# Rescheduling of the pipelined transformer block: stage order on all four compute engines, projection split by token tile, activation-table pre-switching through a scratch element

A Trainium2 kernel in raw Bass, reviewed for correctness before it was run.

## The reference

~~~python
import numpy as np
import jax
import jax.numpy as jnp
def _softmax(x, axis=-1):
    return jax.nn.softmax(x, axis=axis)
def _gelu(x):
    return jax.nn.gelu(x, approximate=True)
def _silu(x):
    return jax.nn.silu(x)
def _sigmoid(x):
    return jax.nn.sigmoid(x)
def _layernorm(x, axis=-1, eps=1e-05):
    m = jnp.mean(x, axis=axis, keepdims=True)
    v = jnp.var(x, axis=axis, keepdims=True)
    return (x - m) / jnp.sqrt(v + eps)
def _scatter_add(tgt, idx, src, axis=0):
    return tgt.at[idx].add(src)
def _segment_sum(src, seg, n):
    return jax.ops.segment_sum(src, seg, n)
kernel_name = 'mk_cond_seq_d1_seqx_r4_1f72d1'
def setup_inputs(seed: int=0):
    np.random.seed(seed)
    _w = jnp.asarray
    def _rec_inputs():
        import jax
        import jax.numpy as jnp
        _rk = jax.random.key(seed)
        x = -0.0003482 + 1 * jax.random.normal(jax.random.fold_in(_rk, 1), (16, 256, 288), jnp.float32)
        _lenS = 256 - jax.random.randint(jax.random.fold_in(_rk, 7), (16,), 0, max(1, 256 // 4) + 1, jnp.int32)
        _lenS2 = 256 - jax.random.randint(jax.random.fold_in(_rk, 8), (16,), 0, max(1, 256 // 4) + 1, jnp.int32)
        cond_1152 = 0.00257642 + 1.0011 * jax.random.normal(jax.random.fold_in(_rk, 11), (16, 288), jnp.float32)
        return (x, cond_1152)
    x, cond_1152 = _rec_inputs()
    def _L0_cond_setup():
        import jax, jax.numpy as jnp
        import numpy as np
        H = 288
        NH = 16
        HD = H // NH
        MLP = int(H * 4.0)
        EPS = 1e-06
        def _ln(z, scale=None):
            m = jnp.mean(z, axis=-1, keepdims=True)
            v = jnp.mean(jnp.square(z - m), axis=-1, keepdims=True)
            y = (z - m) * jax.lax.rsqrt(v + EPS)
            if scale is not None:
                y = y * scale
            return y
        key = jax.random.key(seed)
        ks = jax.random.split(key, 16)
        B, N = (16, 256)
        x = jax.random.normal(ks[0], (B, N, H), dtype=jnp.float32)
        c = jax.random.normal(ks[1], (B, H), dtype=jnp.float32)
        def xav(k, fan_in, fan_out):
            lim = np.sqrt(6.0 / (fan_in + fan_out))
            return jax.random.uniform(k, (fan_in, fan_out), jnp.float32, -lim, lim)
        w_mod = 0.02 * jax.random.normal(ks[2], (H, 6 * H), dtype=jnp.float32)
        b_mod = 0.02 * jax.random.normal(ks[3], (6 * H,), dtype=jnp.float32)
        w_qkv = xav(ks[4], H, 3 * H)
        b_qkv = jnp.zeros((3 * H,), jnp.float32)
        g_q = jnp.ones((HD,), jnp.float32)
        g_k = jnp.ones((HD,), jnp.float32)
        w_proj = xav(ks[5], H, H)
        b_proj = jnp.zeros((H,), jnp.float32)
        w1 = xav(ks[6], H, MLP)
        b1 = jnp.zeros((MLP,), jnp.float32)
        w2 = xav(ks[7], MLP, H)
        b2 = jnp.zeros((H,), jnp.float32)
        return dict(x=x, c=c, w_mod=w_mod, b_mod=b_mod, w_qkv=w_qkv, b_qkv=b_qkv, g_q=g_q, g_k=g_k, w_proj=w_proj, b_proj=b_proj, w1=w1, b1=b1, w2=w2, b2=b2)
    _L0_cond_all = _L0_cond_setup()
    _L0_cond_in = {k: v for k, v in _L0_cond_all.items() if k in ('w_mod', 'b_mod', 'w_qkv', 'b_qkv', 'g_q', 'g_k', 'w_proj', 'b_proj', 'w1', 'b1', 'w2', 'b2')}
    del _L0_cond_all
    return {'x': x, 'cond_1152': cond_1152, 'L0_cond_w_mod': _L0_cond_in['w_mod'], 'L0_cond_b_mod': _L0_cond_in['b_mod'], 'L0_cond_w_qkv': _L0_cond_in['w_qkv'], 'L0_cond_b_qkv': _L0_cond_in['b_qkv'], 'L0_cond_g_q': _L0_cond_in['g_q'], 'L0_cond_g_k': _L0_cond_in['g_k'], 'L0_cond_w_proj': _L0_cond_in['w_proj'], 'L0_cond_b_proj': _L0_cond_in['b_proj'], 'L0_cond_w1': _L0_cond_in['w1'], 'L0_cond_b1': _L0_cond_in['b1'], 'L0_cond_w2': _L0_cond_in['w2'], 'L0_cond_b2': _L0_cond_in['b2']}
def reference(x, cond_1152, L0_cond_w_mod, L0_cond_b_mod, L0_cond_w_qkv, L0_cond_b_qkv, L0_cond_g_q, L0_cond_g_k, L0_cond_w_proj, L0_cond_b_proj, L0_cond_w1, L0_cond_b1, L0_cond_w2, L0_cond_b2):
    import jax
    import jax.numpy as jnp
    def _L0_cond_ref(x, c, w_mod, b_mod, w_qkv, b_qkv, g_q, g_k, w_proj, b_proj, w1, b1, w2, b2):
        import jax, jax.numpy as jnp
        import numpy as np
        H = 288
        NH = 16
        HD = H // NH
        MLP = int(H * 4.0)
        EPS = 1e-06
        def _ln(z, scale=None):
            m = jnp.mean(z, axis=-1, keepdims=True)
            v = jnp.mean(jnp.square(z - m), axis=-1, keepdims=True)
            y = (z - m) * jax.lax.rsqrt(v + EPS)
            if scale is not None:
                y = y * scale
            return y
        B, N, _ = x.shape
        mod = jax.nn.swish(c) @ w_mod + b_mod
        sh_msa, sc_msa, g_msa, sh_mlp, sc_mlp, g_mlp = jnp.split(mod, 6, axis=1)
        xn = _ln(x) * (1 + sc_msa[:, None, :]) + sh_msa[:, None, :]
        qkv = xn @ w_qkv + b_qkv
        qkv = qkv.reshape(B, N, 3, NH, HD).transpose(2, 0, 3, 1, 4)
        q, k, v = (qkv[0], qkv[1], qkv[2])
        q = _ln(q, g_q)
        k = _ln(k, g_k)
        attn = jax.nn.softmax(jnp.einsum('bhqd,bhkd->bhqk', q, k) * HD ** (-0.5), axis=-1)
        o = jnp.einsum('bhqk,bhkd->bhqd', attn, v)
        o = o.transpose(0, 2, 1, 3).reshape(B, N, H) @ w_proj + b_proj
        x = x + g_msa[:, None, :] * o
        xn2 = _ln(x) * (1 + sc_mlp[:, None, :]) + sh_mlp[:, None, :]
        h = jax.nn.gelu(xn2 @ w1 + b1, approximate=True)
        x = x + g_mlp[:, None, :] * (h @ w2 + b2)
        return x
    x = _L0_cond_ref(x, cond_1152, L0_cond_w_mod, L0_cond_b_mod, L0_cond_w_qkv, L0_cond_b_qkv, L0_cond_g_q, L0_cond_g_k, L0_cond_w_proj, L0_cond_b_proj, L0_cond_w1, L0_cond_b1, L0_cond_w2, L0_cond_b2)
    return x
_drawn_inputs = setup_inputs
def setup_inputs(seed=0):
    import zlib
    import numpy as np
    out = dict(_drawn_inputs(seed))
    spreads = {'L0_cond_b_qkv': (0.0, 0.376),
     'L0_cond_g_q': (1.0, 0.6),
     'L0_cond_g_k': (1.0, 0.6),
     'L0_cond_b_proj': (0.0, 0.387),
     'L0_cond_b1': (0.0, 0.515),
     'L0_cond_b2': (0.0, 0.43)}
    factors = {'L0_cond_b_mod': 5.122}
    for name, (base, spread) in spreads.items():
        noise = np.random.default_rng([zlib.crc32(name.encode()), seed]).standard_normal(out[name].shape)
        drawn = base * np.exp(spread * noise) if base else spread * noise
        out[name] = jnp.asarray(drawn.astype(out[name].dtype))
    for name, factor in factors.items():
        out[name] = (out[name] * factor).astype(out[name].dtype)
    return out
~~~

## The kernel before

This version passed the check below.

Parts that the change does not touch are left out, as marked.

~~~python
import concourse.bass as bass
from concourse import mybir
from contextlib import ExitStack
F32 = mybir.dt.float32
F32R = mybir.dt.float32r
F16 = mybir.dt.float16
I32 = mybir.dt.int32
ALU = mybir.AluOpType
ACT = mybir.ActivationFunctionType
AX = mybir.AxisListType
BATCH, TOK, HID = 16, 256, 288
NH, HD, MLP = 16, 18, 1152
P = 128
TT = TOK // P
REST = HID - 2 * P
MT = MLP // P
QUADS = NH // 4
GROUPS = 2 * QUADS
MAXIMA = 2 * GROUPS
HALF = (3 * HID) // 2
VH = HID // 2
SLOT = 64
MROW = 3 * HD
EPS = 1e-6
RSQRT_SEED = float(0x5F3759DF)
CB = 96
CK = CB + 2
WIDE = 2 * P + CB
def cond_block_kernel(nc, x, cond, w_mod, b_mod, w_qkv, b_qkv, g_q, g_k, w_proj, b_proj, w1, b1, w2, b2, out):
    ctx = ExitStack()
    with ctx:
        def sb(name, shape, dt=F32):
            return ctx.enter_context(nc.sbuf_tensor(name, shape, dt))
        def sem(name):
            return ctx.enter_context(nc.semaphore(name))
        gates_dram = nc.dram_tensor("gates_scratch", [BATCH, 2, HID], F32).ap()
        bias_dram = nc.dram_tensor("bias_scratch", [BATCH, 2, 3 * HID], F32).ap()
# ... lines 38 to 40 left out
        wp_hi = sb("wp_hi", [P, 2, HID], F32R)
        wp_lo = sb("wp_lo", [P, 2, HID], F32R)
        wp_c = sb("wp_c", [P, HID], F32R)
        w1_hi = sb("w1_hi", [P, 2, MLP], F32R)
        w1_lo = sb("w1_lo", [P, 2, MLP], F32R)
# ... lines 46 to 63 left out
        v = sb("v", [P, TT, NH, 32])
        ot_c = sb("ot_c", [P, TOK], F32R)
        ps_s0 = ctx.enter_context(nc.psum_tensor("ps_s0", [P, 1024], F32))
        ps_s1 = ctx.enter_context(nc.psum_tensor("ps_s1", [P, 1024], F32))
        ps_o = ctx.enter_context(nc.psum_tensor("ps_o", [P, 1024], F32))
        ps_m = ctx.enter_context(nc.psum_tensor("ps_m", [P, 1024], F32))
        ps_s = (ps_s0, ps_s1)
        (x_a_in, bias_rows_in, sc1_in, x_b_in, gate1_in, sc2_in, gate2_in, bias2_in, x1_moved, out_stored,
         max_rows_in) = [sem(n) for n in (
             "x_a_in", "bias_rows_in", "sc1_in", "x_b_in", "gate1_in", "sc2_in", "gate2_in", "bias2_in",
             "x1_moved", "out_stored", "max_rows_in")]
        (ln1_stats, ln1_var, ln1_eps, ln1_rstd, xhat_ready, x_turned, xt_hi_kept, xt_lo_kept, qkv_done, squared,
         raw_kept, ssq_ready, newton, factor_ready, qk_normed, qk_hi_kept, qk_lo_kept, qk_turned, qk_kept,
         max_scores, max_done, max_split, max_turned, max_kept,
         v_spread) = [sem(n) for n in (
             "ln1_stats", "ln1_var", "ln1_eps", "ln1_rstd", "xhat_ready", "x_turned", "xt_hi_kept", "xt_lo_kept",
             "qkv_done", "squared", "raw_kept", "ssq_ready", "newton", "factor_ready", "qk_normed", "qk_hi_kept",
             "qk_lo_kept", "qk_turned", "qk_kept", "max_scores", "max_done", "max_split", "max_turned", "max_kept",
             "v_spread")]
        (scores_done, exps_done, pv_done, oT_kept, o_back, recip_ready, o_normed, o_turned, ot_hi_kept, ot_lo_kept,
         projected, gated1_ready, x1_ready, ln2_stats, ln2_var, ln2_eps, ln2_rstd, xhat2_ready, ln2_turned,
         lt_hi_kept, lt_lo_kept) = [sem(n) for n in (
             "scores_done", "exps_done", "pv_done", "oT_kept", "o_back", "recip_ready", "o_normed", "o_turned",
             "ot_hi_kept", "ot_lo_kept", "projected", "gated1_ready", "x1_ready", "ln2_stats", "ln2_var", "ln2_eps",
             "ln2_rstd", "xhat2_ready", "ln2_turned", "lt_hi_kept", "lt_lo_kept")]
        (up_done, gelu_done, g_hi_kept, g_lo_kept, down_done, gated2_ready, y_ready) = [sem(n) for n in (
            "up_done", "gelu_done", "g_hi_kept", "g_lo_kept", "down_done", "gated2_ready", "y_ready")]
        NEWTON = 11
        with ExitStack() as prep:
            def tmp(name, shape, dt=F32):
                return prep.enter_context(nc.sbuf_tensor(name, shape, dt))
            def tsem(name):
                return prep.enter_context(nc.semaphore(name))
            wm = tmp("wm", [P, 3, 2 * HID])
            wqs = tmp("wqs", [P, 3, 3 * HID])
            c_in = tmp("c_in", [BATCH, HID])
            c_e = tmp("c_e", [BATCH, HID])
            c_r = tmp("c_r", [BATCH, HID])
            c_s = tmp("c_s", [BATCH, HID])
            cT = tmp("cT", [P, 3, BATCH])
# ... lines 104 to 132 left out
            with nc.Block() as block:
                @block.sync
                def _(sp):
                    sp.dma_start(c_in[:, :], cond).then_inc(c_loaded, 16)
                    for part in range(3):
                        if part:
                            sp.wait_ge(mod_done, 2 * part)
                        cols = slice(part * 2 * HID, (part + 1) * 2 * HID)
                        sp.dma_start(wm[:, 0:2, :], w_mod[0:2 * P, cols].rearrange("(k p) n -> p k n", p=P)).then_inc(wm_in, 16)
                        sp.dma_start(wm[0:REST, 2, :], w_mod[2 * P:HID, cols]).then_inc(wm_in, 16)
# ... lines 143 to 156 left out
                def _(act):
# ... lines 158 to 164 left out
                    act.dma_start(b_rows[:, 1, :], b2.rearrange("(a n) -> a n", a=1)).then_inc(small_in, 16)
                    act.dma_start(b1_cols[:, :], b1.rearrange("(m p) -> p m", p=P), allow_slow_non_contiguous=True).then_inc(small_in, 16)
                    act.dma_start(wp_raw[:, 0:2, :], w_proj[0:2 * P, :].rearrange("(k p) n -> p k n", p=P)).then_inc(wp_in, 16)
                    for r in range(3):
                        act.dma_start(wp_raw[r * REST:(r + 1) * REST, 2, :], w_proj[2 * P:HID, :]).then_inc(wp_in, 16)
                    act.dma_start(w2_raw[:, :, :], w2.rearrange("(m p) n -> p m n", p=P)).then_inc(w2_in, 16)
                    act.wait_ge(c_loaded, 16)
                    act.activation(c_e[:, :], c_in[:, :], ACT.Exp, scale=-1.0).then_inc(silu_e, 1)
                    for n in range(6):
                        act.wait_ge(mod_done, n + 1)
# ... lines 175 to 179 left out
                    act.wait_ge(wp_in, 64)
                    act.activation(wp_hi[:, :, :], wp_raw[:, 0:2, :], ACT.Copy).then_inc(split_hi, 1)
                    act.activation(wp_c[0:CB, :], wp_raw[0:CB, 2, :], ACT.Copy).then_inc(split_hi, 1)
                    act.wait_ge(w2_in, 16)
                    act.activation(w2_hi[:, :, :], w2_raw[:, :, :], ACT.Copy).then_inc(split_hi, 1)
                    act.wait_ge(rows_hi, 1)
                    act.wait_ge(rows_lo, 1)
                    act.dma_start(wp_c[CB:CB + 1, :].bitcast(F32), b_hi[:, 0, :].bitcast(F32)).then_inc(rows_in, 16)
                    act.dma_start(wp_c[CB + 1:CK, :].bitcast(F32), b_lo[:, 0, :].bitcast(F32)).then_inc(rows_in, 16)
                    act.dma_start(w2_b[0:1, :].bitcast(F32), b_hi[:, 1, :].bitcast(F32)).then_inc(rows_in, 16)
                    act.dma_start(w2_b[1:2, :].bitcast(F32), b_lo[:, 1, :].bitcast(F32)).then_inc(rows_in, 16)
# ... lines 191 to 210 left out
                def _(dve):
# ... lines 212 to 259 left out
                    dve.tensor_tensor(w1_lo[:, 1, :], w1_raw[:, 1, :], w1_hi[:, 1, :].bitcast(F32), ALU.subtract).then_inc(split_lo, 1)
                    dve.tensor_tensor(wp_lo[:, :, :], wp_raw[:, 0:2, :], wp_hi[:, :, :].bitcast(F32), ALU.subtract).then_inc(split_lo, 1)
                    dve.tensor_tensor(w2_lo[:, :, :], w2_raw[:, :, :], w2_hi[:, :, :].bitcast(F32), ALU.subtract).then_inc(split_lo, 1)
                    dve.tensor_copy(b_hi[:, :, :], b_rows[:, :, :]).then_inc(rows_hi, 1)
# ... lines 264 to 267 left out
                    dve.wait_ge(gains, 1)
                    dve.tensor_reduce(gmax[:, 0:1], gprod[:, :], AX.X, ALU.max, apply_absolute_value=True).then_inc(gains, 1)
                    dve.wait_ge(gains, 2)
                    dve.tensor_scalar_max(gmax[:, 1:2], gmax[:, 0:1], 1e-30).then_inc(gains, 1)
# ... lines 272 to 311 left out
                def _(pe):
# ... lines 313 to 332 left out
                    for s, chunk in enumerate((0, 3, 1, 4)):
                        for k, w in ((0, P), (1, P), (2, REST)):
                            src = mod[:, chunk * HID + k * P:chunk * HID + k * P + w]
                            if k == 2 and s >= 2:
                                src, w = sc_rest[:, s - 2, :], CB
                            col = 64 + (s * 3 + k) * BATCH
# ... lines 339 to 342 left out
                    for half in range(2):
                        cols = slice(half * HALF, (half + 1) * HALF)
                        dst = ps_o[0:BATCH, 512 * half:512 * half + HALF]
                        for k, rows in ((0, P), (1, P), (2, REST)):
                            pe.matmul(dst, shT[0:rows, 0, k, :], wqs[0:rows, k, cols], start=(k == 0), stop=False)
                        mm = pe.matmul(dst, ones_row[:, :], bq_row[:, cols], start=False, stop=True)
                    mm.then_inc(brow_done, 1)
                    pe.wait_ge(w1_in, 64)
                    for m in range(MT):
                        cols = slice(m * P, (m + 1) * P)
                        for k, rows in ((0, P), (1, P), (2, REST)):
                            w = w1_raw[:, k, cols] if k < 2 else w1_rawc[0:REST, cols]
                            mm = pe.matmul(ps_s1[:, m * BATCH:(m + 1) * BATCH], w, shT[0:rows, 1, k, :], start=(k == 0), stop=(k == 2))
                    mm.then_inc(b2_done, 1)
        x_a = sb("x_a", [P, TT, HID])
        waited = sb("waited", [P, 1])
        stats = sb("stats", [P, TT, 6])
        moments = sb("moments", [P, TT, 2])
        var_eps = sb("var_eps", [P, TT])
        rstd = sb("rstd", [P, TT])
        xhat = sb("xhat", [P, TT, WIDE])
        xt_hi = sb("xt_hi", [P, 2, TOK], F32R)
        xt_lo = sb("xt_lo", [P, 2, TOK], F32R)
        qkv_raw = sb("qkv_raw", [P, TT, 2, HALF])
        squares = sb("squares", [P, TT, 2 * HID])
        ssq = sb("ssq", [P, TT, 2 * NH])
        qk_var = sb("qk_var", [P, TT, 2 * NH])
        qk_r = sb("qk_r", [P, TT, 2 * NH])
        qk_tmp = sb("qk_tmp", [P, TT, 2 * NH])
# ... lines 372 to 382 left out
        o_n = sb("o_n", [P, TT, WIDE])
        ot_hi = sb("ot_hi", [P, 2, TOK], F32R)
        ot_lo = sb("ot_lo", [P, 2, TOK], F32R)
        gated1 = sb("gated1", [P, TT, HID])
        x1_new = sb("x1_new", [P, TT, HID])
        stats2 = sb("stats2", [P, TT, 6])
        moments2 = sb("moments2", [P, TT, 2])
        var_eps2 = sb("var_eps2", [P, TT])
        rstd2 = sb("rstd2", [P, TT])
        xhat2 = sb("xhat2", [P, TT, WIDE])
        lt_hi = sb("lt_hi", [P, 2, TOK], F32R)
# ... lines 394 to 403 left out
        def reuse(eng, semaphore, per_sequence, n):
            if not (isinstance(n, int) and n == 0):
                eng.wait_ge(semaphore, per_sequence * n)
        def iterations(eng, body):
# ... lines 408 to 417 left out
        with nc.Block() as block:
            @block.sync
            def _(sp):
                def body(q, a, b, c, d):
                    if q is not None:
                        reuse(sp, xhat_ready, 4, q)
                        sp.dma_start(x_a[:, :, :], x_t[q]).then_inc(x_a_in, 16)
                        reuse(sp, xt_hi_kept, 3, q)
                        reuse(sp, xt_lo_kept, 3, q)
                        sp.dma_start(sc1[:, :], columns[:, q, 0:3]).then_inc(sc1_in, 16)
                        reuse(sp, qkv_done, 2, q)
                        sp.dma_start(wq_c[CB:CK, :, :].bitcast(F32), bias_dram[q].rearrange("r (c n) -> r c n", c=2)).then_inc(bias_rows_in, 16)
                    if d is not None:
                        reuse(sp, gated2_ready, 2, d)
# ... lines 432 to 446 left out
                    if c is not None:
                        sp.wait_ge(x1_ready, 2 * (c + 1))
                        sp.dma_start(x1_c[:, :, :], x1_new[:, :, :]).then_inc(x1_moved, 16)
                    if a is not None:
                        sp.wait_ge(max_kept, a + 1)
# ... lines 452 to 457 left out
            def _(pe):
# ... lines 459 to 495 left out
                def turn_x(q, b):
                    pe.wait_ge(xhat_ready, 4 * (q + 1))
                    reuse(pe, raw_kept, 2, q)
                    if b is not None:
                        pe.wait_ge(oT_kept, 2 * (b + 1))
                    turn(xhat, ps_o).then_inc(x_turned, 1)
                def qkv(q, t, half):
                    if t == 0 and half == 0:
# ... lines 504 to 510 left out
                    for k in range(2):
                        pe.matmul(dst, xt_hi[:, k, tok], wq_hi[:, k, half, :], start=(k == 0), stop=False)
                        pe.matmul(dst, xt_hi[:, k, tok], wq_lo[:, k, half, :], start=False, stop=False)
                        pe.matmul(dst, xt_lo[:, k, tok], wq_hi[:, k, half, :], start=False, stop=False)
                    mm = pe.matmul(dst, xt_c[0:CK, tok], wq_c[0:CK, half, :], start=False, stop=True)
                    if half == 1:
                        mm.then_inc(qkv_done, 1)
# ... lines 518 to 528 left out
                def maxima(a, first, last):
                    for u in range(first, last):
# ... lines 531 to 536 left out
                        for jj in range(2):
                            j = 2 * quad + jj
                            mm = pe.matmul(ps_s1[:, 512 * parity + jj * TOK:512 * parity + (jj + 1) * TOK],
                                           qT[at:at + MROW, j, qt * P:(qt + 1) * P], kT[at:at + MROW, j, :], start=True, stop=True)
                        mm.then_inc(max_scores, 1)
                def turn_max(a):
# ... lines 543 to 548 left out
                def turn_o_back(a, b):
                    pe.wait_ge(oT_kept, 2 * (b + 1))
                    pe.wait_ge(exps_done, GROUPS * (b + 1))
                    if a is not None:
                        pe.wait_ge(qk_kept, 4 * a + 2)
                    for t in range(TT):
                        for quad in range(QUADS):
                            mm = pe.transpose(ps_s0[:, t * 512 + quad * P:t * 512 + (quad + 1) * P],
                                              oT[:, quad * TOK + t * P:quad * TOK + (t + 1) * P], ident[:, :])
                        mm.then_inc(o_back, 1)
                def turn_o(b):
                    pe.wait_ge(o_normed, 3 * (b + 1))
                    turn(o_n, ps_s0).then_inc(o_turned, 1)
                def project(b):
                    pe.wait_ge(ot_hi_kept, 2 * (b + 1))
                    pe.wait_ge(ot_lo_kept, 2 * (b + 1))
                    for t in range(TT):
                        tok = slice(t * P, (t + 1) * P)
                        dst = ps_s0[:, 512 * t:512 * t + HID]
                        for k in range(2):
                            pe.matmul(dst, ot_hi[:, k, tok], wp_hi[:, k, :], start=(k == 0), stop=False)
                            pe.matmul(dst, ot_hi[:, k, tok], wp_lo[:, k, :], start=False, stop=False)
                            pe.matmul(dst, ot_lo[:, k, tok], wp_hi[:, k, :], start=False, stop=False)
                        pe.matmul(dst, ot_c[0:CK, tok], wp_c[0:CK, :], start=False, stop=True).then_inc(projected, 1)
                def turn_ln2(c):
                    pe.wait_ge(xhat2_ready, 4 * (c + 1))
                    reuse(pe, gated2_ready, 2, c)
                    turn(xhat2, ps_m).then_inc(ln2_turned, 1)
                def mlp_up(c, m):
                    if m == 0:
                        pe.wait_ge(lt_hi_kept, 3 * (c + 1))
                        pe.wait_ge(lt_lo_kept, 3 * (c + 1))
                    if m >= 2:
                        pe.wait_ge(gelu_done, MT * c + m - 1)
                    dst = ps_m[:, 512 * (m % 2):512 * (m % 2) + TOK]
                    cols = slice(m * P, (m + 1) * P)
                    for k in range(2):
                        pe.matmul(dst, w1_hi[:, k, cols], lt_hi[:, k, :], start=(k == 0), stop=False)
                        pe.matmul(dst, w1_hi[:, k, cols], lt_lo[:, k, :], start=False, stop=False)
                        pe.matmul(dst, w1_lo[:, k, cols], lt_hi[:, k, :], start=False, stop=False)
                    pe.matmul(dst, w1_c[0:CB, cols], lt_c[0:CB, :], start=False, stop=True).then_inc(up_done, 1)
                def mlp_down(c, first, last):
                    for n in range(first, last):
                        t, r = n // (3 * MT + 1), n % (3 * MT + 1)
                        dst = ps_m[:, 512 * t:512 * t + HID]
                        tok = slice(t * P, (t + 1) * P)
                        if r == 0:
                            if t == 0:
                                pe.wait_ge(gelu_done, MT * (c + 1))
                            pe.matmul(dst, ones2[:, :], w2_b[:, :], start=True, stop=False)
                            continue
                        m, part = (r - 1) // 3, (r - 1) % 3
                        if t == 0 and part == 0:
                            pe.wait_ge(g_hi_kept, MT * c + m + 1)
                        if t == 0 and part == 2:
                            pe.wait_ge(g_lo_kept, MT * c + m + 1)
                        g = g_lo if part == 2 else g_hi
                        w = w2_lo if part == 1 else w2_hi
                        mm = pe.matmul(dst, g[:, m, tok], w[:, m, :], start=False, stop=(r == 3 * MT))
                        if r == 3 * MT:
                            mm.then_inc(down_done, 1)
                PIECE = 2 * (3 * MT + 1) // GROUPS
                def body(q, a, b, c, d):
                    Q, A, B, C, D = (n is not None for n in (q, a, b, c, d))
                    def filler(g):
                        if D:
                            mlp_down(d, g * PIECE, (g + 1) * PIECE)
                    def up(first, last):
                        if C:
                            for m in range(first, last):
                                mlp_up(c, m)
                    def max_of(first, last):
                        if A:
                            maxima(a, first, last)
# ... lines 623 to 632 left out
                        turn_qk(a, b, 1)
                    if C:
                        turn_ln2(c)
                    if B:
                        turn_o_back(a, b)
                    if Q:
                        qkv(q, 0, 0)
                        qkv(q, 0, 1)
                    max_of(0, 2)
                    up(0, 2)
                    if B:
                        turn_o(b)
                    max_of(2, 3)
                    up(2, 3)
                    max_of(3, 4)
                    if Q:
                        qkv(q, 1, 0)
                    max_of(4, 6)
                    if B:
                        project(b)
                    max_of(6, 8)
                    if Q:
                        qkv(q, 1, 1)
                    max_of(8, 10)
                    up(3, 4)
                    max_of(10, 12)
                    up(4, 5)
                    max_of(12, 16)
                    up(5, 6)
                    if A:
                        turn_max(a)
                    up(6, 9)
                iterations(pe, body)
            @block.scalar
            def _(act):
                def exps(b, g):
                    act.wait_ge(scores_done, GROUPS * b + g + 1)
                    if g >= 2:
                        act.wait_ge(pv_done, GROUPS * b + g - 1)
                    act.activation(probs[:, g % 2, :], ps_s[g % 2][:, :], ACT.Exp, scale=score_scale[:, 0:1]).then_inc(exps_done, 1)
                def keep_oT(b, half):
                    act.wait_ge(pv_done, GROUPS * b + 4 * half + 4)
# ... lines 675 to 684 left out
                def keep_o_hi(b):
                    act.wait_ge(o_turned, b + 1)
                    reuse(act, projected, 2, b)
                    act.activation(ot_hi[:, :, :].rearrange("p k t -> p (k t)"), ps_s0[:, 0:512], ACT.Copy).then_inc(ot_hi_kept, 1)
                    act.activation(ot_c[0:CB, :], ps_s0[0:CB, 512:512 + TOK], ACT.Copy).then_inc(ot_hi_kept, 1)
                def square(a, t):
                    act.wait_ge(raw_kept, 2 * a + t + 1)
                    reuse(act, ssq_ready, 2, a)
# ... lines 693 to 718 left out
                                   bias=bias2[:, m:m + 1]).then_inc(gelu_done, 1)
                def keep_g_hi(c, m):
                    act.wait_ge(gelu_done, MT * c + m + 1)
                    act.activation(g_hi[:, m, :], g_full[:, m, :], ACT.Copy).then_inc(g_hi_kept, 1)
                def gelus(c, first, last):
                    for m in range(first, last):
                        gelu(c, m)
                        if m > first:
                            keep_g_hi(c, m - 1)
                    keep_g_hi(c, last - 1)
                def body(q, a, b, c, d):
                    Q, A, B, C, D = (n is not None for n in (q, a, b, c, d))
                    if A:
                        square(a, 0)
                        square(a, 1)
                    for g in range(GROUPS):
                        if B:
                            exps(b, g)
                        if B and g == 5:
                            keep_oT(b, 0)
                        if A and g in (3, 5):
                            keep_qk_hi(a, g // 5)
                    if B:
                        keep_oT(b, 1)
                    if Q:
                        keep_hi(q, ps_o, x_turned, sc1_in, sc1, xt_hi, xt_c, xt_hi_kept, qkv_done, 2)
                    if C:
                        keep_hi(c, ps_m, ln2_turned, sc2_in, sc2, lt_hi, lt_c, lt_hi_kept, up_done, MT)
                    if Q:
                        keep_raw(q, 0)
                    if C:
                        gelu(c, 0)
                        gelu(c, 1)
                        keep_g_hi(c, 0)
                    if B:
                        keep_o_hi(b)
                    if C:
                        keep_g_hi(c, 1)
                        gelus(c, 2, 3)
                    if Q:
                        keep_raw(q, 1)
                    if C:
                        gelus(c, 3, 6)
                    if A:
                        keep_max(a)
                    if C:
                        gelus(c, 6, 9)
                iterations(act, body)
            @block.vector
            def _(dve):
                def moments_of(n, src_in, src_count, src, st, mo, ve, stats_sem, var_sem, eps_sem):
                    dve.wait_ge(src_in, src_count * (n + 1))
                    for t in range(TT):
                        dve.bn_stats(st[:, t, :], src[:, t, :]).then_inc(stats_sem, 1)
                    dve.wait_ge(stats_sem, 2 * (n + 1))
                    dve.memset(waited[:, :], 0.0)
                    for t in range(TT):
                        dve.bn_aggr(mo[:, t, :], st[:, t, :]).then_inc(var_sem, 1)
                    dve.wait_ge(var_sem, 2 * (n + 1))
                    dve.tensor_scalar_add(ve[:, :], mo[:, :, 1], EPS).then_inc(eps_sem, 1)
                def normalise(n, src, mo, rs, rs_ready, dst, ready, turned):
                    dve.wait_ge(rs_ready, n + 1)
                    reuse(dve, turned, 1, n)
# ... lines 782 to 787 left out
                def keep_lo(n, ps, scales, hi, lo, stacked, hi_kept, kept):
# ... lines 789 to 792 left out
                    dve.wait_ge(hi_kept, 3 * n + 3)
                    mid = slice(REST, 2 * REST)
                    dve.scalar_tensor_tensor(out=stacked[mid, :], in0=ps[mid, 512:512 + TOK], scalar=scales[mid, 2:3],
                                             in1=stacked[mid, :].bitcast(F32), op0=ALU.mult, op1=ALU.subtract).then_inc(kept, 1)
                def keep_o_lo(b):
                    dve.wait_ge(ot_hi_kept, 2 * b + 1)
                    dve.tensor_tensor(ot_lo[:, :, :].rearrange("p k t -> p (k t)"), ps_s0[:, 0:512],
                                      ot_hi[:, :, :].rearrange("p k t -> p (k t)").bitcast(F32), ALU.subtract).then_inc(ot_lo_kept, 1)
                    dve.wait_ge(ot_hi_kept, 2 * b + 2)
                    mid = slice(REST, 2 * REST)
                    dve.tensor_tensor(ot_c[mid, :], ps_s0[mid, 512:512 + TOK], ot_c[mid, :].bitcast(F32), ALU.subtract).then_inc(ot_lo_kept, 1)
                def o_over_sum(b):
                    reuse(dve, o_turned, 1, b)
                    for t in range(TT):
                        dve.wait_ge(o_back, 2 * b + t + 1)
                        heads = ps_s0[:, t * 512:(t + 1) * 512].rearrange("p (h e) -> p h e", e=32)
                        dve.reciprocal(recip[:, t, :], heads[:, :, HD]).then_inc(recip_ready, 1)
                        dve.wait_ge(recip_ready, 2 * b + t + 1)
# ... lines 811 to 842 left out
                def keep_qk(a, t, b):
                    if b is not None and t == 0:
                        dve.wait_ge(scores_done, GROUPS * (b + 1))
                    src = ps_s[t][:, :].bitcast(F16)
# ... lines 847 to 850 left out
                def row_max(a, first, last):
                    for u in range(first, last):
                        quad, qt, parity = u // 4, u // 2 % 2, u % 2
                        dve.wait_ge(max_scores, MAXIMA * a + u + 1)
                        dve.tensor_reduce(neg_max[:, qt, parity, 2 * quad:2 * quad + 2],
                                          ps_s1[:, 512 * parity:512 * (parity + 1)].rearrange("p (j n) -> p j n", j=2), AX.X, ALU.max,
                                          negate=True).then_inc(max_done, 1)
                def spread_v(a, b):
                    if b is not None:
# ... lines 860 to 867 left out
                    reuse(dve, max_turned, 1, a)
                    dve.tensor_copy(max_parts[:, :, :, 0, :], neg_max[:, :, :, :]).then_inc(max_split, 1)
                    dve.wait_ge(max_split, 2 * a + 1)
                    dve.tensor_tensor(max_parts[:, :, :, 1, :], neg_max[:, :, :, :], max_parts[:, :, :, 0, :], ALU.subtract).then_inc(max_split, 1)
                def gate(n, t, done, gate_in, src, g, dst, ready, used):
                    if t == 0:
                        dve.wait_ge(gate_in, 16 * (n + 1))
                        reuse(dve, used, 2, n)
                    dve.wait_ge(done, 2 * n + t + 1)
                    dve.tensor_tensor(dst[:, t, :], src[:, 512 * t:512 * t + HID], g[:, :], ALU.mult).then_inc(ready, 1)
                def body(q, a, b, c, d):
                    Q, A, B, C, D = (n is not None for n in (q, a, b, c, d))
                    if A:
                        sum_squares(a, 0)
                        sum_squares(a, 1)
                        rsqrt(a)
                        norm_qk(a, 0)
                        norm_qk(a, 1)
                    if Q:
                        moments_of(q, x_a_in, 16, x_a, stats, moments, var_eps, ln1_stats, ln1_var, ln1_eps)
                    if D:
                        gate(d, 0, down_done, gate2_in, ps_m, gate2, gated2, gated2_ready, y_ready)
                    if Q:
                        normalise(q, x_a, moments, rstd, ln1_rstd, xhat, xhat_ready, x_turned)
                    if C:
                        moments_of(c, x1_ready, 2, x1_new, stats2, moments2, var_eps2, ln2_stats, ln2_var, ln2_eps)
                        normalise(c, x1_new, moments2, rstd2, ln2_rstd, xhat2, xhat2_ready, ln2_turned)
                    if D:
                        gate(d, 1, down_done, gate2_in, ps_m, gate2, gated2, gated2_ready, y_ready)
                    def max_of(first, last):
                        if A:
                            row_max(a, first, last)
                    if A:
                        keep_qk(a, 0, b)
                    if Q:
                        dve.wait_ge(sc1_in, 16 * (q + 1))
                        keep_lo(q, ps_o, sc1, xt_hi, xt_lo, xt_c, xt_hi_kept, xt_lo_kept)
                    if A:
                        spread_v(a, b)
                        keep_qk(a, 1, b)
                    if C:
                        dve.wait_ge(sc2_in, 16 * (c + 1))
                        keep_lo(c, ps_m, sc2, lt_hi, lt_lo, lt_c, lt_hi_kept, lt_lo_kept)
                    if B:
                        o_over_sum(b)
                    max_of(0, 3)
                    if B:
                        keep_o_lo(b)
                    max_of(3, 16)
                    if A:
                        split_max(a)
                    if B:
                        gate(b, 0, projected, gate1_in, ps_s0, gate1, gated1, gated1_ready, x1_ready)
                        gate(b, 1, projected, gate1_in, ps_s0, gate1, gated1, gated1_ready, x1_ready)
                iterations(dve, body)
            @block.gpsimd
            def _(pool):
                def power(n, ve, eps_added, rs, ready):
                    pool.wait_ge(eps_added, n + 1)
                    pool.tensor_tensor(rs[:, :], ve[:, :], neg_half[:, :], ALU.pow).then_inc(ready, 1)
                def factor(a, t):
# ... lines 929 to 939 left out
                def add_x(b):
# ... lines 941 to 943 left out
                    for t in range(TT):
                        pool.wait_ge(gated1_ready, 2 * b + t + 1)
                        pool.tensor_tensor(x1_new[:, t, :], x_b[:, t, :], gated1[:, t, :], ALU.add).then_inc(x1_ready, 1)
                def keep_g_lo(c, m):
                    if m == 0:
                        reuse(pool, down_done, 2, c)
                    pool.wait_ge(g_hi_kept, MT * c + m + 1)
                    pool.tensor_tensor(g_lo[:, m, :], g_full[:, m, :], g_hi[:, m, :].bitcast(F32), ALU.subtract).then_inc(g_lo_kept, 1)
                def add_x1(d):
                    pool.wait_ge(x1_moved, 16 * (d + 1))
                    reuse(pool, out_stored, 16, d)
                    for t in range(TT):
                        pool.wait_ge(gated2_ready, 2 * d + t + 1)
                        pool.tensor_tensor(y[:, t, :], x1_c[:, t, :], gated2[:, t, :], ALU.add).then_inc(y_ready, 1)
                def body(q, a, b, c, d):
                    Q, A, B, C, D = (n is not None for n in (q, a, b, c, d))
                    if A:
                        factor(a, 0)
                        factor(a, 1)
                        keep_qk_lo(a, 0)
                    if Q:
                        power(q, var_eps, ln1_eps, rstd, ln1_rstd)
                    if A:
                        keep_qk_lo(a, 1)
                    if C:
                        power(c, var_eps2, ln2_eps, rstd2, ln2_rstd)
                    if D:
                        add_x1(d)
                    if C:
                        for m in range(MT):
                            keep_g_lo(c, m)
                    if B:
                        add_x(b)
                iterations(pool, body)
_INS = ['x', 'cond_1152', 'L0_cond_w_mod', 'L0_cond_b_mod', 'L0_cond_w_qkv', 'L0_cond_b_qkv', 'L0_cond_g_q',
        'L0_cond_g_k', 'L0_cond_w_proj', 'L0_cond_b_proj', 'L0_cond_w1', 'L0_cond_b1', 'L0_cond_w2', 'L0_cond_b2']
_OUT = ((BATCH, TOK, HID), 'float32')
def kernel(**inputs):
# ... lines 982 to 984 left out
    from concourse.bass_utils import run_bass_kernel_spmd as _run
    nc = _bacc.Bacc("TRN2", target_bir_lowering=False, num_devices=1)
    arrays, args = {}, []
    for name in _INS:
        a = _np.ascontiguousarray(inputs[name])
        arrays[f"in_{name}_dram"] = a
        args.append(nc.dram_tensor(f"in_{name}_dram", a.shape, _mybir.dt.from_np(a.dtype), kind="ExternalInput").ap())
    shape, dtype = _OUT
    args.append(nc.dram_tensor("out_0_dram", shape, _mybir.dt.from_np(_np.dtype(dtype)), kind="ExternalOutput").ap())
# ... lines 994 to 997 left out
~~~

## The change

The change shortens the steady-state iteration by letting each engine start on work whose inputs are already there. Layer-norm statistics and their powers come first on the Vector and Pool engines, the squares are interleaved with the first softmax exponentials, and the output projection and the second QKV tile are spread between the score-maxima matmuls. Two one-element activations on a scratch tile `warm` bring in the Gelu table and later the Exp table while ScalarE would otherwise be waiting. `warm` is zeroed once by the Vector engine, and ScalarE waits on `warm_set` before its first iteration.

~~~diff
--- before.py
+++ after.py
@@ -87,8 +87,9 @@
              "ot_hi_kept", "ot_lo_kept", "projected", "gated1_ready", "x1_ready", "ln2_stats", "ln2_var", "ln2_eps",
              "ln2_rstd", "xhat2_ready", "ln2_turned", "lt_hi_kept", "lt_lo_kept")]
         (up_done, gelu_done, g_hi_kept, g_lo_kept, down_done, gated2_ready, y_ready) = [sem(n) for n in (
             "up_done", "gelu_done", "g_hi_kept", "g_lo_kept", "down_done", "gated2_ready", "y_ready")]
+        warm_set = sem("warm_set")
         NEWTON = 11
         with ExitStack() as prep:
             def tmp(name, shape, dt=F32):
                 return prep.enter_context(nc.sbuf_tensor(name, shape, dt))
@@ -355,8 +356,9 @@
                             mm = pe.matmul(ps_s1[:, m * BATCH:(m + 1) * BATCH], w, shT[0:rows, 1, k, :], start=(k == 0), stop=(k == 2))
                     mm.then_inc(b2_done, 1)
         x_a = sb("x_a", [P, TT, HID])
         waited = sb("waited", [P, 1])
+        warm = sb("warm", [1, 1])
         stats = sb("stats", [P, TT, 6])
         moments = sb("moments", [P, TT, 2])
         var_eps = sb("var_eps", [P, TT])
         rstd = sb("rstd", [P, TT])
@@ -558,19 +560,19 @@
                         mm.then_inc(o_back, 1)
                 def turn_o(b):
                     pe.wait_ge(o_normed, 3 * (b + 1))
                     turn(o_n, ps_s0).then_inc(o_turned, 1)
-                def project(b):
-                    pe.wait_ge(ot_hi_kept, 2 * (b + 1))
-                    pe.wait_ge(ot_lo_kept, 2 * (b + 1))
-                    for t in range(TT):
-                        tok = slice(t * P, (t + 1) * P)
-                        dst = ps_s0[:, 512 * t:512 * t + HID]
-                        for k in range(2):
-                            pe.matmul(dst, ot_hi[:, k, tok], wp_hi[:, k, :], start=(k == 0), stop=False)
-                            pe.matmul(dst, ot_hi[:, k, tok], wp_lo[:, k, :], start=False, stop=False)
-                            pe.matmul(dst, ot_lo[:, k, tok], wp_hi[:, k, :], start=False, stop=False)
-                        pe.matmul(dst, ot_c[0:CK, tok], wp_c[0:CK, :], start=False, stop=True).then_inc(projected, 1)
+                def project(b, t):
+                    if t == 0:
+                        pe.wait_ge(ot_hi_kept, 2 * (b + 1))
+                        pe.wait_ge(ot_lo_kept, 2 * (b + 1))
+                    tok = slice(t * P, (t + 1) * P)
+                    dst = ps_s0[:, 512 * t:512 * t + HID]
+                    for k in range(2):
+                        pe.matmul(dst, ot_hi[:, k, tok], wp_hi[:, k, :], start=(k == 0), stop=False)
+                        pe.matmul(dst, ot_hi[:, k, tok], wp_lo[:, k, :], start=False, stop=False)
+                        pe.matmul(dst, ot_lo[:, k, tok], wp_hi[:, k, :], start=False, stop=False)
+                    pe.matmul(dst, ot_c[0:CK, tok], wp_c[0:CK, :], start=False, stop=True).then_inc(projected, 1)
                 def turn_ln2(c):
                     pe.wait_ge(xhat2_ready, 4 * (c + 1))
                     reuse(pe, gated2_ready, 2, c)
                     turn(xhat2, ps_m).then_inc(ln2_turned, 1)
@@ -641,24 +643,26 @@
                     max_of(0, 2)
                     up(0, 2)
                     if B:
                         turn_o(b)
-                    max_of(2, 3)
+                    max_of(2, 4)
                     up(2, 3)
-                    max_of(3, 4)
+                    max_of(4, 6)
                     if Q:
                         qkv(q, 1, 0)
-                    max_of(4, 6)
+                    max_of(6, 8)
                     if B:
-                        project(b)
-                    max_of(6, 8)
+                        project(b, 0)
+                    max_of(8, 10)
+                    if B:
+                        project(b, 1)
+                    max_of(10, 12)
+                    up(3, 4)
+                    max_of(12, 14)
+                    up(4, 5)
+                    max_of(14, 16)
                     if Q:
                         qkv(q, 1, 1)
-                    max_of(8, 10)
-                    up(3, 4)
-                    max_of(10, 12)
-                    up(4, 5)
-                    max_of(12, 16)
                     up(5, 6)
                     if A:
                         turn_max(a)
                     up(6, 9)
@@ -727,14 +731,13 @@
                             keep_g_hi(c, m - 1)
                     keep_g_hi(c, last - 1)
                 def body(q, a, b, c, d):
                     Q, A, B, C, D = (n is not None for n in (q, a, b, c, d))
-                    if A:
-                        square(a, 0)
-                        square(a, 1)
                     for g in range(GROUPS):
                         if B:
                             exps(b, g)
+                        if A and g < 2:
+                            square(a, g)
                         if B and g == 5:
                             keep_oT(b, 0)
                         if A and g in (3, 5):
                             keep_qk_hi(a, g // 5)
@@ -743,8 +746,10 @@
                     if Q:
                         keep_hi(q, ps_o, x_turned, sc1_in, sc1, xt_hi, xt_c, xt_hi_kept, qkv_done, 2)
                     if C:
                         keep_hi(c, ps_m, ln2_turned, sc2_in, sc2, lt_hi, lt_c, lt_hi_kept, up_done, MT)
+                    if C:
+                        act.activation(warm[:, :], warm[:, :], ACT.Gelu_apprx_tanh)
                     if Q:
                         keep_raw(q, 0)
                     if C:
                         gelu(c, 0)
@@ -753,20 +758,24 @@
                     if B:
                         keep_o_hi(b)
                     if C:
                         keep_g_hi(c, 1)
-                        gelus(c, 2, 3)
+                        gelus(c, 2, 5)
                     if Q:
                         keep_raw(q, 1)
                     if C:
-                        gelus(c, 3, 6)
+                        gelus(c, 5, 6)
                     if A:
                         keep_max(a)
                     if C:
                         gelus(c, 6, 9)
+                    if A:
+                        act.activation(warm[:, :], warm[:, :], ACT.Exp)
+                act.wait_ge(warm_set, 1)
                 iterations(act, body)
             @block.vector
             def _(dve):
+                dve.memset(warm[:, :], 0.0).then_inc(warm_set, 1)
                 def moments_of(n, src_in, src_count, src, st, mo, ve, stats_sem, var_sem, eps_sem):
                     dve.wait_ge(src_in, src_count * (n + 1))
                     for t in range(TT):
                         dve.bn_stats(st[:, t, :], src[:, t, :]).then_inc(stats_sem, 1)
@@ -876,22 +885,24 @@
                     dve.wait_ge(done, 2 * n + t + 1)
                     dve.tensor_tensor(dst[:, t, :], src[:, 512 * t:512 * t + HID], g[:, :], ALU.mult).then_inc(ready, 1)
                 def body(q, a, b, c, d):
                     Q, A, B, C, D = (n is not None for n in (q, a, b, c, d))
+                    if Q:
+                        moments_of(q, x_a_in, 16, x_a, stats, moments, var_eps, ln1_stats, ln1_var, ln1_eps)
+                    if C:
+                        moments_of(c, x1_ready, 2, x1_new, stats2, moments2, var_eps2, ln2_stats, ln2_var, ln2_eps)
                     if A:
                         sum_squares(a, 0)
                         sum_squares(a, 1)
                         rsqrt(a)
+                    if Q:
+                        normalise(q, x_a, moments, rstd, ln1_rstd, xhat, xhat_ready, x_turned)
+                    if A:
                         norm_qk(a, 0)
                         norm_qk(a, 1)
-                    if Q:
-                        moments_of(q, x_a_in, 16, x_a, stats, moments, var_eps, ln1_stats, ln1_var, ln1_eps)
                     if D:
                         gate(d, 0, down_done, gate2_in, ps_m, gate2, gated2, gated2_ready, y_ready)
-                    if Q:
-                        normalise(q, x_a, moments, rstd, ln1_rstd, xhat, xhat_ready, x_turned)
-                    if C:
-                        moments_of(c, x1_ready, 2, x1_new, stats2, moments2, var_eps2, ln2_stats, ln2_var, ln2_eps)
+                    if C:
                         normalise(c, x1_new, moments2, rstd2, ln2_rstd, xhat2, xhat2_ready, ln2_turned)
                     if D:
                         gate(d, 1, down_done, gate2_in, ps_m, gate2, gated2, gated2_ready, y_ready)
                     def max_of(first, last):
@@ -909,12 +920,12 @@
                         dve.wait_ge(sc2_in, 16 * (c + 1))
                         keep_lo(c, ps_m, sc2, lt_hi, lt_lo, lt_c, lt_hi_kept, lt_lo_kept)
                     if B:
                         o_over_sum(b)
-                    max_of(0, 3)
+                    max_of(0, 4)
                     if B:
                         keep_o_lo(b)
-                    max_of(3, 16)
+                    max_of(4, 16)
                     if A:
                         split_max(a)
                     if B:
                         gate(b, 0, projected, gate1_in, ps_s0, gate1, gated1, gated1_ready, x1_ready)
@@ -956,18 +967,17 @@
                         pool.wait_ge(gated2_ready, 2 * d + t + 1)
                         pool.tensor_tensor(y[:, t, :], x1_c[:, t, :], gated2[:, t, :], ALU.add).then_inc(y_ready, 1)
                 def body(q, a, b, c, d):
                     Q, A, B, C, D = (n is not None for n in (q, a, b, c, d))
+                    if Q:
+                        power(q, var_eps, ln1_eps, rstd, ln1_rstd)
+                    if C:
+                        power(c, var_eps2, ln2_eps, rstd2, ln2_rstd)
                     if A:
                         factor(a, 0)
                         factor(a, 1)
                         keep_qk_lo(a, 0)
-                    if Q:
-                        power(q, var_eps, ln1_eps, rstd, ln1_rstd)
-                    if A:
                         keep_qk_lo(a, 1)
-                    if C:
-                        power(c, var_eps2, ln2_eps, rstd2, ln2_rstd)
                     if D:
                         add_x1(d)
                     if C:
                         for m in range(MT):
~~~

## The check

The check is the build for the chip, then a run in the instruction-level simulator with its race detector on. The run must end, and the outputs must be finite and agree with the reference within bounds. The ways it can end:

A. it passes
B. a data race: two accesses to the same memory (SBUF, PSUM or DRAM) that nothing orders, a PSUM bank conflict among them
C. a semaphore race: a wait that different increments can meet, or an increment or clear that is not ordered with a wait and can change what the wait sees
D. deadlock or hang: instructions wait on each other for ever, whether the build finds the cycle, the simulator stops, or the run times out
E. NaN or inf turns up in an output or on the way
F. wrong values: finite, but they differ from the reference by more than the check allows
G. a read of memory that was never written or still holds another tile's data, or an access out of bounds
H. the build refuses the kernel: no space, an operand or instruction that the hardware rules do not allow, or a check of the builder such as low-precision accumulation
I. the chip stops the program with an error

## The review, before the run

**PE against DVE, maxima and projection.** PE now runs maxima 0–1, `turn_o`, 2–3, 4–5, `qkv(q,1,0)`, 6–7, `project(b,0)`. DVE runs `o_over_sum`, row maxima 0–3, `keep_o_lo`, then 4–15. With two parities, maximum 5 needs row maximum 3, which precedes `keep_o_lo`. Maximum 6 needs row maximum 4, behind `keep_o_lo`, which waits on ACT `keep_o_hi`. That needs `turn_o` and `up(0,2)`, both already issued on PE. There is no cycle.

**Split projection.** `project(b, 0)` still waits for all of `ot_hi_kept` and `ot_lo_kept`, so both halves of `ps_s0` have been read before it writes. `project(b, 1)` follows in program order. `projected` still rises by 2 per sequence, and gate 0 reads a different bank from the one tile 1 writes.

**MLP against `keep_raw(q, 1)`.** ACT now runs gelus 2–4 before `keep_raw(q, 1)`.
- `up(3)` needs gelu 1 and `up(4)` needs gelu 2. Both `up` calls precede `qkv(q,1,1)` on PE, so gelus 3 and 4 can finish.
- `up(5)` needs gelu 3, `up(7)` needs gelu 5, and `up(8)` needs gelu 6, which follows `keep_max`. `turn_max` precedes `up(6)`. This is safe.
- Next-iteration writes to `ps_o` follow an `exps` that sits behind `keep_raw` in ACT order.

**Squares.** `square(a, g)` runs for g = 0 and 1 whether or not B holds. It waits on `raw_kept` from the previous iteration. `keep_qk_hi` at g = 3 comes after both squares, so DVE's `sum_squares` can finish.

**DVE and Pool order.** DVE runs both `moments_of` calls, then `rsqrt`, then `normalise(q)`. Pool runs `power(q)`, `power(c)`, then `factor`. The orders agree. `x1_ready` for c comes from the previous iteration's `add_x`, and `x_a` depends on the previous `normalise`. `var_eps` and `var_eps2` are rewritten only after the earlier `normalise` has waited for its power.

**`warm`, ordering.** `dve.memset(warm[:, :], 0.0).then_inc(warm_set, 1)` meets `act.wait_ge(warm_set, 1)` once, outside the loop, so there is no uninitialised read. Later accesses are all on ACT. Between any two of them ACT waits on work that follows the earlier one, such as `gelu_done`, or `pv_done` after `exps_done`. One extra semaphore and four bytes per partition should fit.

**`warm`, values.** This place deserves the least trust. Both activations are in place:
`act.activation(warm[:, :], warm[:, :], ACT.Gelu_apprx_tanh)` and `act.activation(warm[:, :], warm[:, :], ACT.Exp)`. The memset happens once, so the element carries over between iterations and Exp is applied to its own result sixteen times. Taking one iteration of lag per stage:
- first A iteration: exp(0) = 1
- second: exp(1) = 2.718
- third, with C active: gelu ≈ 2.71, exp ≈ 15
- fourth: gelu ≈ 15, exp ≈ 3.3e6
- fifth: exp(3.3e6) overflows fp32 (limit about 88.7) to +inf

Gelu is close to the identity for large positive inputs, so it does not pull the value back. A different lag moves the overflow by an iteration at most. From there the element stays non-finite.

Nothing reads `warm` into the result, so the output would still be right. What decides is whether the simulator rejects a non-finite value written by an instruction. A simulator that uses NaN to mark unwritten memory plausibly checks values along the way. A separate destination column, with the input kept at zero, would have avoided the growth.

**Numerics.** No arithmetic on the real data changed. Accumulation order within each PSUM group is the same.

Chances: A 31%, B 5%, C 2%, D 4%, E 53%, F 1%, G 1%, H 3%, I 0%.

Forecast: E.

## The result

The version produced NaN or inf.

~~~text
NonfiniteError: dt.float32@warm_set:[[1, 1], [1, 1]]_acted has 1 nonfinite elements, 100%
~~~

## The repair

A later version passed the same check. Against the failing version:

~~~diff
--- before.py
+++ after.py
@@ -352,18 +352,19 @@
                     for m in range(MT):
                         cols = slice(m * P, (m + 1) * P)
                         for k, rows in ((0, P), (1, P), (2, REST)):
                             w = w1_raw[:, k, cols] if k < 2 else w1_rawc[0:REST, cols]
                             mm = pe.matmul(ps_s1[:, m * BATCH:(m + 1) * BATCH], w, shT[0:rows, 1, k, :], start=(k == 0), stop=(k == 2))
                     mm.then_inc(b2_done, 1)
         x_a = sb("x_a", [P, TT, HID])
         waited = sb("waited", [P, 1])
         warm = sb("warm", [1, 1])
+        unused = sb("unused", [1, 1])
         stats = sb("stats", [P, TT, 6])
         moments = sb("moments", [P, TT, 2])
         var_eps = sb("var_eps", [P, TT])
         rstd = sb("rstd", [P, TT])
         xhat = sb("xhat", [P, TT, WIDE])
         xt_hi = sb("xt_hi", [P, 2, TOK], F32R)
         xt_lo = sb("xt_lo", [P, 2, TOK], F32R)
         qkv_raw = sb("qkv_raw", [P, TT, 2, HALF])
         squares = sb("squares", [P, TT, 2 * HID])
@@ -742,19 +743,19 @@
                         if A and g in (3, 5):
                             keep_qk_hi(a, g // 5)
                     if B:
                         keep_oT(b, 1)
                     if Q:
                         keep_hi(q, ps_o, x_turned, sc1_in, sc1, xt_hi, xt_c, xt_hi_kept, qkv_done, 2)
                     if C:
                         keep_hi(c, ps_m, ln2_turned, sc2_in, sc2, lt_hi, lt_c, lt_hi_kept, up_done, MT)
                     if C:
-                        act.activation(warm[:, :], warm[:, :], ACT.Gelu_apprx_tanh)
+                        act.activation(unused[:, :], warm[:, :], ACT.Gelu_apprx_tanh)
                     if Q:
                         keep_raw(q, 0)
                     if C:
                         gelu(c, 0)
                         gelu(c, 1)
                         keep_g_hi(c, 0)
                     if B:
                         keep_o_hi(b)
                     if C:
@@ -763,19 +764,19 @@
                     if Q:
                         keep_raw(q, 1)
                     if C:
                         gelus(c, 5, 6)
                     if A:
                         keep_max(a)
                     if C:
                         gelus(c, 6, 9)
                     if A:
-                        act.activation(warm[:, :], warm[:, :], ACT.Exp)
+                        act.activation(unused[:, :], warm[:, :], ACT.Exp)
                 act.wait_ge(warm_set, 1)
                 iterations(act, body)
             @block.vector
             def _(dve):
                 dve.memset(warm[:, :], 0.0).then_inc(warm_set, 1)
                 def moments_of(n, src_in, src_count, src, st, mo, ve, stats_sem, var_sem, eps_sem):
                     dve.wait_ge(src_in, src_count * (n + 1))
                     for t in range(TT):
                         dve.bn_stats(st[:, t, :], src[:, t, :]).then_inc(stats_sem, 1)
~~~

## Which parts matter

Each of these was run through the same check:

- only the part of the repair at lines 361 to 361 (from `stats = sb("stats", [P, TT, 6])`) of the failing version: produced NaN or inf, as before
- the repair without its part at lines 751 to 751 (from `act.activation(warm[:, :], warm[:, :], ACT.Gelu_apprx_tanh)`) of the failing version: passed the check
- the repair without its part at lines 772 to 772 (from `act.activation(warm[:, :], warm[:, :], ACT.Exp)`) of the failing version: produced NaN or inf, as before

## Why

**The fault.** The scratch element `warm` is both source and destination of an activation that repeats on every trip with A active:

`act.activation(warm[:, :], warm[:, :], ACT.Exp)`

The element is zeroed once, before the loop, by `dve.memset(warm[:, :], 0.0).then_inc(warm_set, 1)`. Nothing resets it afterwards, so each Exp takes the result of the previous one as its input, either directly or after the in-place Gelu has updated it.

**The arithmetic.** Take Exp alone and count its executions from the memset:
- first Exp: exp(0) = 1
- second: exp(1) ≈ 2.718
- third: exp(2.718) ≈ 15.15
- fourth: exp(15.15) ≈ 3.8e6
- fifth: exp(3.8e6), while fp32 overflows for inputs above about 88.7

The fifth result is therefore infinite. In the failing version the in-place Gelu also runs between Exps on trips with C active. It leaves 0 at 0 and is close to the identity for large positive values. If Gelu ran before every Exp, the chain would be about 1, 2.32, 9.9 and 2.1e4, and the fifth Exp would still overflow. With at most one Gelu between two Exps, as here, the overflow falls on the fifth Exp.

**The message.** It names one float32 element with access pattern `[[1, 1], [1, 1]]` and the suffix `_acted`, with 100% of it nonfinite. That fits a one-element activation on `warm`, the `[1, 1]` tile. The label reads `warm_set`, which in the code is the semaphore. How the tool forms that label is not shown, but no semaphore holds a float32 element that an activation could produce.

**The repair.** It adds `unused = sb("unused", [1, 1])` and makes both activations write there while still reading `warm`. Then `warm` stays 0 and every Exp is exp(0) = 1.

The runs of parts show which line counts:
- Adding the `unused` tile alone fails as before. It is only the place the result goes.
- With Exp redirected and Gelu left in place, the check passes. Gelu of 0 is 0, so that in-place update never moves the value.
- With Gelu redirected and Exp left in place, the check fails as before.

The necessary part is therefore the Exp line, together with the tile it writes. Redirecting Gelu was not needed for this check. It keeps `warm` a constant whichever function is applied to it.

**Cure or silence.** This is a cure. The growth itself is gone, not just the report of it, and the check was not loosened. Both functions are still issued at the same points in ScalarE's order.

**What has nothing to do with it.** The split projection, the reordered maxima, the moved squares and the Vector and Pool reordering are unchanged between the failing and the passing version.

**Not settled.** The message names neither the instruction nor the trip. It does not say whether the check tripped on the Exp that produced infinity or on a later activation that met it, although the producer comes first. Whether the early table switches save any time is not shown either.

## On a chip

Probably only the checker objects: `warm` is new in this change, and every line that touches it is in the diff, so no result depends on it. The Trainium skill's page "ScalarE: Activation LUTs" gives +Inf → +Inf as exp's special result and names no error for it. This rests on the code and that page; nothing was run on a chip.

## The review in hindsight

The review named the cause and chose the right letter. The deciding step was to carry the scratch element's value from one trip to the next: "The memset happens once, so the element carries over between iterations and Exp is applied to its own result sixteen times." It then worked the chain out to the fifth Exp and compared it with the fp32 limit of about 88.7.

It also judged Gelu correctly ("it does not pull the value back"), which agrees with the failing version, where the in-place Gelu did not keep the value finite. The run that left Gelu in place and passed had Exp redirected, so it only shows that Gelu at 0 does no harm. The way out it offered, a separate destination with the input kept at zero, is what the repair does.

Its doubt was about the checker, not the arithmetic: whether a nonfinite value in an element that no output reads would be rejected. The list under The check settled part of that, since ending E covers NaN or inf "on the way". No real flaw shows in the steps that decided the forecast.

## What to carry to other kernels

When a dummy instruction is added only for a side effect, such as bringing in an activation table, treat its operand as real data and follow the value over all trips of the loop. An in-place function inside a loop is an iteration: check whether the starting value is a fixed point, as 0 is for Gelu, or grows, as Exp does from 0 past fp32 in five steps. Reading from a constant element and writing to a separate one stops the growth; check as well that the function is finite at that constant, because the simulator here rejected a nonfinite value that no output reads.
